# A change to a kernel

A Trainium2 kernel in raw Bass. Each change is traced through the code before it is run; then its result is given, and at the end why.

## The inputs

From the reference program:

~~~python
kernel_name = 'mk_gnn_resnorm_d4_gnn_r32_4e3367'
~~~

The reference program's inputs, by name, type and shape:

~~~text
x: float32 [3125, 128]
src: int32 [103125]
dst: int32 [103125]
edge_attr_32: float32 [103125, 32]
edge_type_50: int32 [103125]
L0_gnn_W: float32 [128, 128]
L0_gnn_att_src: float32 [4, 32]
L0_gnn_att_dst: float32 [4, 32]
L0_gnn_bias: float32 [128]
L0_gnn_bn_gamma: float32 [128]
L0_gnn_bn_beta: float32 [128]
L0_gnn_ln_gamma: float32 [128]
L0_gnn_ln_beta: float32 [128]
L0_gnn_res_W: float32 [128, 128]
L0_gnn_res_b: float32 [128]
L0_gnn_bnres_gamma: float32 [128]
L0_gnn_bnres_beta: float32 [128]
L1_gnn_W: float32 [128, 128]
L1_gnn_b: float32 [128]
L1_gnn_gamma: float32 [128]
L1_gnn_beta: float32 [128]
L2_gnn_bases: float32 [4, 128, 128]
L2_gnn_comps: float32 [50, 4]
L2_gnn_alpha: float32 [50, 1]
L3_gnn_W1: float32 [160, 256]
L3_gnn_b1: float32 [256]
L3_gnn_g1: float32 [256]
L3_gnn_be1: float32 [256]
L3_gnn_W2: float32 [256, 128]
L3_gnn_b2: float32 [128]
L3_gnn_Wu: float32 [256, 128]
L3_gnn_bu: float32 [128]
L3_gnn_gu: float32 [128]
L3_gnn_beu: float32 [128]
~~~

## The kernel

This version passes the check below. Parts that the changes do not touch are left out, as marked.

~~~python
from contextlib import ExitStack
import concourse.bass as bass
from concourse import mybir
F32 = mybir.dt.float32
BF16 = mybir.dt.bfloat16
F16 = mybir.dt.float16
I32 = mybir.dt.int32
ALU = mybir.AluOpType
ACT = mybir.ActivationFunctionType
AX_X = mybir.AxisListType.X
ENG = mybir.EngineType
P = 128
N, E, D = 3125, 103125, 128
HEADS, HC = 4, 32
EDIM, HID = 32, 256
REL, BASES = 50, 4
NT = -(-N // P)
LAST = N - (NT - 1) * P
NPAD = NT * P
# ... lines 20 to 23 left out
SPAD = SG * P
# ... lines 25 to 29 left out
GROUP = HALF
# ... lines 31 to 46 left out
ROW3 = EDGE3 + 1
NACC = 5
# ... lines 49 to 67 stand in the diff
        def sb(name, shape, dt=F32):
            return ctx.enter_context(nc.sbuf_tensor(name, shape, dt))
        def sem(name):
            return ctx.enter_context(nc.semaphore(name))
        events = {}
        def ev(name):
# ... lines 74 to 79 stand in the diff
        g_dram = nc.dram_tensor("g_dram", (P, SLOTS, D), F32, kind="Internal").ap()
        p_dram = nc.dram_tensor("p_dram", (NPAD, ROW3), F32, kind="Internal").ap()
        slot_dram = [nc.dram_tensor(f"slot_dram{k}", (SPAD, 1), I32, kind="Internal").ap() for k in range(5)]
        acc_dram = [nc.dram_tensor(f"acc_dram{k}", (ACC_ROWS, D), F32, kind="Internal").ap() for k in range(NACC)]
        X = sb("X", [P, NT, D])
        H = sb("H", [P, NT, D])
        ACCB = sb("ACCB", [P, NT * HID])
        T12 = sb("T12", [P, SPAD * 8])
        T1 = T12[:, 0:NT * D].rearrange("p (t f) -> p t f", f=D)
        T2 = T12[:, NT * D:2 * NT * D].rearrange("p (t f) -> p t f", f=D)
        ACC1 = ACCB[:, 0:NT * D].rearrange("p (t f) -> p t f", f=D)
        ACC1B = ACCB[:, NT * D:2 * NT * D].rearrange("p (t f) -> p t f", f=D)
        ACC3 = ACCB[:, 0:NT * HID].rearrange("p (t f) -> p t f", f=HID)
        ARENA = sb("ARENA", [P, SPAD * 21])
        def carve(buf, at, *dims):
            n = 1
            for d in dims:
                n *= d
            names = "abcd"[:len(dims)]
# ... lines 99 to 104 stand in the diff
        REST = [carve(T12, SPAD * 4 * k, SPAD, HEADS) for k in range(2)]
        DR, SR, TR, DL, HI, LO, VALID, FIRST = [carve(ARENA, SPAD * (12 + k), SG, P) for k in range(8)]
# ... lines 107 to 110 left out
        spread = ACCB[:, 0:6 * HALF * P].bitcast(BF16)
# ... lines 112 to 122 left out
        MT = carve(ACCB, 0, SPAD, HEADS)
        FIRSTC = T12[:, SPAD * 4:SPAD * 5]
# ... lines 125 to 127 left out
        COEF = carve(ARENA, 0, SPAD, BASES)
# ... lines 129 to 172 left out
        ident = sb("ident", [P, P])
# ... lines 174 to 176 left out
        ones = sb("ones", [P, 2])
        VEC = sb("VEC", [P, len(VECS), D])
        B1 = sb("B1", [P, EXT3])
        G1 = sb("G1", [P, HID])
# ... lines 181 to 186 stand in the diff
        bas = sb("bas", [P, BASES, D])
        coef = sb("coef", [REL, BASES + 1])
# ... lines 189 to 192 left out
        W2T = carve(ARENA, SPAD * 20, 2, D)
        W2U = carve(ARENA, SPAD * 20 + 2 * D, 2, D)
# ... lines 195 to 198 left out
        SMN = carve(T12, 2 * NT * D, 4, NT, 4)
# ... lines 200 to 203 left out
        stat = sb("stat", [P, 4, P])
# ... lines 205 to 208 left out
        jendi = carve(ACCB[:, 0:2 * ET].bitcast(I32), 0, 2, ET)
# ... lines 210 to 212 left out
        SS = sb("SS", [P, 4, RING3])
        GR = sb("GR", [P, RING, D])
# ... lines 215 to 221 stand in the diff
            return WIDE[:, b * 512:b * 512 + n]
        NODES = WIDE[:, 0:NT * D].rearrange("p (t f) -> p t f", f=D)
        IOTAP = bank(7, P)
        SUMS = WIDE[:, 0:POSITIONS * HID].rearrange("p (t f) -> p t f", f=HID)
        EXTP = WIDE[:, EXT_AT:EXT_AT + NT * EXC].rearrange("p (t f) -> p t f", f=EXC)
# ... lines 227 to 232 stand in the diff
            return v.unsqueeze(2).broadcast_to([P, v.shape[1], n])
        landed = [sem(f"gather_landed{q}") for q in range(RING)]
        attr_landed = [sem(f"attr_landed{q}") for q in range(RING)]
        l1_landed = landed + [sem(f"gather_landed{q}") for q in range(RING, LRING)]
        weights_loaded = sem("weights_loaded")
# ... lines 238 to 245 stand in the diff
            def __call__(self, ins):
                ins.then_inc(self.s, 1)
# ... lines 248 to 274 left out
        def place_registers(engine, i, q, row):
            return nc.values_load_multi_w_load_instructions(
                places[0:1, row, bass.ds(i * RING3 + q, MS)], engines=[engine], min_val=0,
                max_val=NT - 1 if row == 1 else POSITIONS - 1,
                skip_runtime_bounds_check_because="the slot table is clamped to the node tiles when it is made")[1]
        def tile_registers(engine, i, ahead=0, step=RING, n=RING):
            return nc.values_load_multi_w_load_instructions(
                ttab[0:1, 1, bass.ds(i * step + ahead, n)], engines=[engine], min_val=0, max_val=NT - 1,
                skip_runtime_bounds_check_because="the slot table is clamped to the node tiles when it is made")[1]
        @block.sync
        def _(sp):
# ... lines 286 to 295 stand in the diff
                 (W2s[:, :, :], W2.rearrange("(k p) f -> p k f", p=P)),
                 (Wus[:, :, :], Wu.rearrange("(k p) f -> p k f", p=P)),
                 (B1[:, 0:HID], b1.partition_broadcast(P)), (G1[:, :], g1.partition_broadcast(P)),
                 (BE1[:, :], be1.partition_broadcast(P)), (b2c[:, :], b2.unsqueeze(1))]
            w += [(VEC[:, k, :], vec[name].partition_broadcast(P)) for k, name in enumerate(VECS)]
            assert len(w) == WLOADS
            for dst, s in w:
                sp.dma_start(dst, s).then_inc(weights_loaded, 16)
            sp.wait_ge(stage_done, STAGE["slots_made"])
            for k in range(2):
                sp.dma_start(slot_dram[k].rearrange("(g p) a -> p (g a)", p=P), sloti[:, k, :]).then_inc(ev("slots_stored"), 16)
# ... lines 307 to 312 stand in the diff
                sp.dma_start(slot_dram[k].rearrange("(g p) a -> p (g a)", p=P), sloti[:, k, :]).then_inc(ev("slots_stored"), 16)
            sp.wait_ge(ev("slots_stored"), 80)
            sp.wait_ge(stage_done, STAGE["rows_made"])
# ... lines 316 to 320 left out
            with sp.Fori(0, ITER) as i:
                for h in range(2):
                    for q in range(h * HALF, (h + 1) * HALF):
# ... lines 324 to 329 stand in the diff
            for k in range(NACC):
                sp.dma_start(acc_dram[k].rearrange("(t p) f -> p t f", p=P),
                             carve(T12, 0, NT + 1, D)).then_inc(ev("acc_zero_stored"), 16)
            sp.wait_ge(stage_done, STAGE["l1_ready"])
# ... lines 334 to 339 left out
            sp.wait_ge(stage_done, STAGE["l2_mixes_done"])
            sp.wait_ge(ev("l2_gathered"), SLOTS + 3 + MS)
            for k, dst in enumerate([T1, T2, ACC1, ACC1B, H[:, :, :]]):
                sp.dma_start(dst, acc_dram[k][0:NPAD, :].rearrange("(t p) f -> p t f", p=P)).then_inc(ev("acc_loaded"), 16)
            sp.wait_ge(stage_done, STAGE["p_made"])
            store_nodes(p_dram, PN).then_inc(ev("p_stored"), 16)
            sp.wait_ge(stage_done, STAGE["l3_ready"])
# ... lines 347 to 359 left out
            sp.wait_ge(stage_done, STAGE["out_made"])
            sp.dma_start(out[0:(NT - 1) * P, :].rearrange("(t p) f -> p t f", p=P), X[:, 0:NT - 1, :]).then_inc(ev("out_stored"), 16)
            sp.dma_start(out[(NT - 1) * P:N, :], X[0:LAST, NT - 1, :]).then_inc(ev("out_stored"), 16)
            sp.wait_ge(ev("out_stored"), 32)
        @block.gpsimd
        def _(pool):
# ... lines 366 to 373 left out
            pool.wait_ge(stage_done, STAGE["slots_made"])
# ... lines 375 to 398 left out
            pool.wait_ge(stage_done, STAGE["scatter_rows_made"])
# ... lines 400 to 409 left out
            pool.sem_inc(ev("scatters_done"), 1)
            pool.wait_ge(stage_done, STAGE["x3_made"])
# ... lines 412 to 424 left out
        def _(pe):
            def transpose_nodes(tile):
                for t in range(NT):
                    last = pe.transpose(NODES[:, t, :], tile[:, t, :], ident[:, :])
                return last
            def project(tile_t, w):
# ... lines 431 to 444 stand in the diff
                last = pe.matmul(WIDE[:, a:a + n], ones[0:1, 0:1].broadcast_to([1, P]), jend[0:1, 0, a:a + n], start=True, stop=True)
            last.then_inc(ev("ends_spread"), 1)
            pe.wait_ge(ev("x_loaded"), 32)
# ... lines 448 to 457 stand in the diff
                    pe.wait_ge(ev("column_copied"), n - 2)
                for g in range(SG):
                    last = pe.transpose(WIDE[:, b * 512 + g * P:b * 512 + (g + 1) * P], arr[:, g, :], ident[:, :])
                last.then_inc(ev("column_turned"), 1)
            pe.wait_ge(stage_done, STAGE["base_scale"])
            pe.matmul(bank(7, 2), ones[0:1, 0:1].broadcast_to([1, P]), wsum[0:1, 2:4], start=True, stop=True).then_inc(ev("base_scale_spread"), 1)
            pe.wait_ge(stage_done, STAGE["a_zeros"])
# ... lines 465 to 481 left out
            pe.wait_ge(stage_done, STAGE["edge_values"])
# ... lines 483 to 489 left out
            pe.wait_ge(stage_done, STAGE["slot_max_made"])
# ... lines 491 to 498 left out
            pe.wait_ge(stage_done, STAGE["carries_made"])
# ... lines 500 to 504 left out
            pe.wait_ge(stage_done, STAGE["max_made"])
# ... lines 506 to 521 left out
            pe.sem_inc(ev("l0_sums"), LONG)
            def l0_sum(i, g):
# ... lines 524 to 526 left out
                pe.wait_ge(ev("l0_messages"), i * LONG + g + 2)
                for k in range(GROUP):
                    q = g * GROUP + k
                    t = bass.ds(ts[k], 1)
                    pe.matmul(NODES[:, t, :].rearrange("p a b -> p (a b)"), OH01[:, h * HALF + k, :], GX[:, q, :],
# ... lines 532 to 534 left out
                              start=False, stop=False, skip_group_check=True)
                    last = pe.matmul(DEGP, LOA0[:, h, k, :], HIA0[:, h, k, :], start=False, stop=False,
# ... lines 537 to 549 stand in the diff
            project(T1, W1Ts[:, :]).then_inc(ev("l1_h"), 1)
            pe.wait_ge(stage_done, STAGE["l1_ready"])
            clear_nodes().then_inc(ev("l1_cleared"), 1)
            pe.wait_ge(ev("l1_cleared"), 1)
            pe.sem_inc(ev("l1_sums"), 2)
            pe.sem_inc(ev("l1_types_turned"), 2)
            pe.sem_inc(ev("l1_coefs"), 2)
# ... lines 557 to 584 left out
            pe.wait_ge(stage_done, STAGE["l2_scaled"])
            transpose_nodes(T1).then_inc(ev("nodes_turned"), 1)
            pe.wait_ge(ev("nodes_turned_copied"), 4)
# ... lines 588 to 592 left out
            pe.wait_ge(stage_done, STAGE["l2_y_parts"])
            pe.sem_inc(ev("l2_turned"), MS)
            pe.sem_inc(ev("l2_gathered"), MS)
            pe.sem_inc(ev("l2_summed"), MS)
            def turn(j, q):
                pe.wait_ge(ev("l2_onehot"), j + 1)
                pe.wait_ge(ev("l2_turned_copied"), j + 1)
                turned = bank(7, P).bitcast(F16)
# ... lines 601 to 627 left out
            pe.wait_ge(stage_done, STAGE["x3_made"])
            transpose_nodes(X).then_inc(ev("nodes_turned"), 1)
            pe.wait_ge(ev("nodes_turned_copied"), 5)
            pe.wait_ge(stage_done, STAGE["l3_w1_centered"])
# ... lines 632 to 644 left out
            pe.wait_ge(stage_done, STAGE["l3_w1_ready"])
            for t in range(NT):
                if t >= 4:
                    pe.wait_ge(ev("l3_p_copied"), t - 3)
                pe.matmul(bank(t % 4, EXT3), T1[:, t, :], W1xs[:, :], start=True, stop=True).then_inc(ev("l3_p"), 1)
# ... lines 650 to 659 left out
            project(T1, Wus[:, 0, :]).then_inc(ev("l3_xu"), 1)
            pe.sem_inc(ev("l3_sums"), 2 * MS)
            pe.sem_inc(ev("l3_edge_part"), RING)
# ... lines 663 to 680 left out
            pe.wait_ge(stage_done, STAGE["l3_ready"])
# ... lines 682 to 690 left out
            for n, src in enumerate((ACC3[:, :, 0:D], ACC3[:, :, D:2 * D])):
                transpose_nodes(src).then_inc(ev("l3_turned"), 1)
                pe.wait_ge(ev("l3_turned_copied"), n + 1)
            for t in range(NT):
                pe.matmul(NODES[:, t, :], T1[:, t, :], W2U[:, 0, :], start=True, stop=False)
                last = pe.matmul(NODES[:, t, :], T2[:, t, :], W2U[:, 1, :], start=False, stop=True)
            last.then_inc(ev("l3_u"), 1)
        @block.scalar
        def _(act):
            link = Chain(act, act_step)
            devs = [0]
# ... lines 702 to 713 stand in the diff
                act.wait_ge(var_ready, devs[0])
# ... lines 715 to 725 stand in the diff
            def a_rows(i, b):
                act.wait_ge(ev("a_onehot"), i * ABUFS + b + 1)
# ... lines 728 to 730 left out
            def a_stage(i, b):
                ts = tile_registers(ENG.Activation, i, b * HALF, ABUFS * HALF, HALF)
                for k in range(HALF):
                    last = copy(ADNS[:, b, k, :, :], ADNB[:, :, bass.ds(ts[k], 1), :].rearrange("p c a b -> p c (a b)"))
# ... lines 735 to 752 left out
            act.wait_ge(stage_done, STAGE["ex_argument"])
            act.activation(EXF[:, :, 0:HEADS], EXF[:, :, 0:HEADS], ACT.Exp).then_inc(ev("ex"), 1)
            act.wait_ge(ev("ex"), 1)
            copy(EXB[:, :, 0:4], EXF[:, :, 0:HEADS]).then_inc(ev("ex_part"), 1)
            act.wait_ge(ev("ex_rest"), 1)
            copy(EXB[:, :, 12:16], REST[0]).then_inc(ev("ex_part"), 1)
            act.wait_ge(ev("ex_rest"), 2)
            copy(EXB[:, :, 8:12], REST[1]).then_inc(ev("ex_part"), 1)
            def l0_cast(i, g):
                h = g % 2
                act.wait_ge(ev("l0_onehot"), i * LONG + g + 1)
                copy(OHB[:, h, :, :], OH01[:, h * HALF:(h + 1) * HALF, :]).then_inc(ev("l0_onehot_cast"), 1)
# ... lines 765 to 768 left out
                              ).then_inc(ev(f"l0_loaded{g}"), 16)
                l0_cast(i, g)
# ... lines 771 to 781 stand in the diff
            copy(T1, NODES).then_inc(ev("nodes_turned_copied"), 1)
            act.sem_inc(ev("l1_coefs_copied"), 1)
            with act.Fori(0, ITER) as i:
                for h in range(2):
# ... lines 786 to 788 left out
                    copy(OTT[:, h, :, :].rearrange("p k e -> p (k e)"), LASTB[:, 0:HALF * P // 2].bitcast(BF16)
# ... lines 790 to 796 left out
            act.wait_ge(ev("nodes_turned"), 4)
            copy(T2, NODES).then_inc(ev("nodes_turned_copied"), 1)
            for t in range(NT):
                act.wait_ge(ev("l2_y"), t + 1)
                copy(YP[0][:, t, :], bank(t % 4)).then_inc(ev("l2_y_high"), 1)
            act.sem_inc(ev("l2_turned_copied"), 1)
            act.sem_inc(ev("l2_sum_copied"), 2)
            def copy_turned(j, q):
# ... lines 805 to 807 left out
                copy(OT2[:, q % MS, :, :].rearrange("p a b -> p (a b)"), bank(7, P).bitcast(F16)).then_inc(ev("l2_turned_copied"), 1)
            def mix_first(j, q):
                act.wait_ge(ev("l2_gathered"), j + 1 + MS)
                act.wait_ge(ev("l2_summed"), j + 1)
                for b in (1, 0):
                    last = act.activation(MSG2[:, b, q % MS, :], bank(q % MS)[:, b * D:(b + 1) * D], ACT.Copy,
                                          scale=COEF[:, bass.ds(j, 1), b:b + 1].rearrange("p a b -> p (a b)"))
# ... lines 815 to 817 left out
            act.wait_ge(stage_done, STAGE["l2_coef_tail"])
# ... lines 819 to 822 left out
            with act.Fori(0, ITER) as i:
                for q in range(RING):
# ... lines 825 to 828 left out
                    copy(GR[:, q, :], bank(5 + q % 2, D)).then_inc(ev("l2_sum_copied"), 1)
                    copy_turned(j + 4, q + 4)
            normalise(X)
            act.wait_ge(ev("nodes_turned"), 5)
            copy(T1, NODES).then_inc(ev("nodes_turned_copied"), 1)
# ... lines 834 to 836 left out
            copy(W1ET.rearrange("p k f -> p (k f)"), bank(2, 2 * EDIM)).then_inc(ev("w1t_copied"), 1)
# ... lines 838 to 844 left out
            copy(W2T.rearrange("p k f -> p (k f)"), WIDE[:, 0:2 * P]).then_inc(ev("w2t_copied"), 1)
            act.wait_ge(ev("w2u"), 1)
            link(copy(W2U.rearrange("p k f -> p (k f)"), WIDE[:, 0:2 * P]))
            copy(B2U[:, :], WIDE[:, 2 * P:3 * P]).then_inc(ev("w2u_copied"), 1)
            act.sem_inc(ev("l3_gelu"), MS)
            act.sem_inc(ev("l3_sums_copied"), BANKS3 - 1)
# ... lines 851 to 867 left out
            act.wait_ge(stage_done, STAGE["l3_ready"])
# ... lines 869 to 874 left out
            copy(ACC3[:, NT - 1, :], SUMS[:, (NT - 1) % BANKS3 * 2 + (NT - 1) // BANKS3 % 2, :]).then_inc(ev("l3_sums_copied"), 1)
            for n, dst in enumerate((T1, T2)):
                act.wait_ge(ev("l3_turned"), n + 1)
                copy(dst, NODES).then_inc(ev("l3_turned_copied"), 1)
            normalise(T1)
            act.wait_ge(stage_done, STAGE["u_normed"])
            act.activation(T1, T1, ACT.Gelu).then_inc(ev("u_gelu"), 1)
            normalise(X)
# ... lines 883 to 889 stand in the diff
                v.sem_inc(stage_done, 1)
            def tt(out, a, b, op):
                return v.tensor_tensor(out, a, b, op)
            def ts1(out, a, s, op, s2=None, op2=None):
                if op2 is None:
                    return v.tensor_scalar(out, a, s, None, op)
                return v.tensor_scalar(out, a, s, s2, op, op2)
            def inverse_deviation(n):
# ... lines 898 to 905 stand in the diff
                    last = v.bn_aggr(out=mean_var[:, t, :], in_=row_stats[:, t, :])
                link(last)
                link(ts1(stat[:, 1, 0:NT], mean_var[:, :, 1], EPS, ALU.add))
                v.sem_inc(var_ready, 1)
                inverse_deviation(NT)
# ... lines 911 to 917 stand in the diff
                v.wait_ge(ev("ln_normed"), normed[0])
# ... lines 919 to 943 stand in the diff
            v.memset(X[:, NT - 1, :], 0.0).then_inc(ev("padding_zero"), 1)
            link(v.memset(ones[:, :], 1.0))
            v.wait_ge(ev("iotas"), 4)
            link(ts1(ident[:, :], iota[:, :], pcol[:, 0:1], ALU.is_equal))
            link(ts1(identb[:, :], iota[:, :], pcol[:, 0:1], ALU.is_equal))
            link(v.tensor_copy(identh[:, :], ident[:, :]))
            link(ts1(tri[:, :], iota[:, :], pcol[:, 0:1], ALU.is_lt))
            link(ts1(trashcol[:, 0:1], pcol[:, :], float(TRASH), ALU.add))
            link(ts1(trashcol[:, 1:2], pcol[:, :], float(TRASH - NPAD // 2), ALU.add))
# ... lines 953 to 970 left out
            for tile, place in ((1, 3), (4, 5)):
# ... lines 972 to 976 left out
                link(v.scalar_tensor_tensor(out=slots[:, place, :], in0=fives, scalar=-float(BANKS3), in1=slots[:, tile, :],
                                            op0=ALU.mult, op1=ALU.add))
                link(v.scalar_tensor_tensor(out=slots[:, place, :], in0=slots[:, place, :], scalar=2.0, in1=fives,
                                            op0=ALU.mult, op1=ALU.add))
                for n in (2, 4):
# ... lines 982 to 987 stand in the diff
            link(v.tensor_reduce(wsum[:, 0:1], flat_bases, AX_X, ALU.max))
            link(v.tensor_reduce(wsum[:, 1:2], flat_bases, AX_X, ALU.min))
            link(v.scalar_tensor_tensor(out=wsum[:, 0:1], in0=wsum[:, 1:2], scalar=-1.0, in1=wsum[:, 0:1], op0=ALU.mult, op1=ALU.max))
# ... lines 991 to 996 stand in the diff
            made("att_made")
# ... lines 998 to 1025 left out
            for part in range(3):
                link(v.tensor_copy(coefb[:, part, :], coef[:, 0:BASES]))
                if part < 2:
                    link(tt(coef[:, 0:BASES], coef[:, 0:BASES], coefb[:, part, :], ALU.subtract))
            link(v.memset(zerob[:, :], 0.0))
            for part in range(3):
# ... lines 1032 to 1037 stand in the diff
            v.wait_ge(ev("column_copied"), 5)
            link(ts1(SRC[:, :], SRC[:, :], -float(NPAD // 2), ALU.add))
            v.sem_inc(ev("a_onehot"), ABUFS)
            v.sem_inc(ev("a_picked"), 2)
# ... lines 1042 to 1050 left out
            def a_pick(i, b):
# ... lines 1052 to 1054 left out
                tt(PICK, bank(h)[:, 0:HALF * NT * HEADS].rearrange("p (k t c) -> p k t c", k=HALF, c=HEADS),
                   HIA[:, b, :, :].unsqueeze(3).broadcast_to([P, HALF, NT, HEADS]), ALU.mult).then_inc(ev("a_masked"), 1)
                v.wait_ge(ev("a_masked"), n + 1)
                v.tensor_reduce(AS[:, bass.ds(n * HALF, HALF), :], PICK.rearrange("p k t c -> p k c t"),
                                AX_X, ALU.add).then_inc(ev("a_picked"), 1)
# ... lines 1060 to 1088 left out
            for n, row in enumerate((R_FM, R_LM, R_FD, R_LD)):
# ... lines 1090 to 1092 left out
                v.sem_inc(ev("end_row_copied"), 1)
# ... lines 1094 to 1123 left out
            for n in range(HEADS + 1):
                v.wait_ge(ev("max_turned"), n + 1)
                b = (n % 2) * 1024
                dst = MT[:, :, n] if n < HEADS else FIRSTC
                link(v.tensor_copy(dst, WIDE[:, b:b + SPAD]))
                v.sem_inc(ev("max_copied"), 1)
# ... lines 1130 to 1139 left out
            v.sem_inc(ev("ex_rest"), 1)
# ... lines 1141 to 1143 left out
            v.sem_inc(ev("ex_rest"), 1)
# ... lines 1145 to 1148 left out
            v.sem_inc(ev("l0_messages"), 1)
            def l0_messages(i, g):
                at = i * LRING + g * GROUP
                h = g % 2
                column = [P, GROUP, P]
# ... lines 1154 to 1163 left out
                tt(messages, messages,
                   EXF[:, bass.ds(at, GROUP), 0:HEADS].unsqueeze(3).broadcast_to([P, GROUP, HEADS, HC]),
                   ALU.mult).then_inc(ev("l0_messages"), 1)
# ... lines 1167 to 1179 left out
            link(leaky(SMN[:, 2, :, :], SMN[:, 2, :, :]))
            link(tt(SMN[:, 3, :, :], ADN[:, :, 4:8], ADN[:, :, 0:4], ALU.add))
            link(leaky(SMN[:, 3, :, :], SMN[:, 3, :, :]))
            link(tt(SMN[:, 0, :, :], SMN[:, 3, :, :], SMN[:, 2, :, :], ALU.subtract))
            made("loop_argument")
            v.wait_ge(ev("loop_ex"), 1)
            link(tt(SMN[:, 2, :, :], EXT[:, :, 0:HEADS], EXL, ALU.add))
            link(v.reciprocal(SMN[:, 3, :, :], SMN[:, 2, :, :]))
            by_head = [P, NT, HEADS, HC]
# ... lines 1189 to 1203 stand in the diff
            link(ts1(stat[:, 1, 0:NT], DIS[:, 1, :], 1.0, ALU.add))
            link(ts1(stat[:, 1, NT:2 * NT], DIS[:, 1, :], 1.0, ALU.max))
            link(ts1(HAS[:, :], DIS[:, 1, :], 0.0, ALU.is_gt))
            v.sem_inc(var_ready, 1)
            inverse_deviation(2 * NT)
            link(v.tensor_copy(DIS[:, 0, :], stat[:, 3, 0:NT]))
            link(tt(DIS[:, 1, :], stat[:, 3, NT:2 * NT], HAS[:, :], ALU.mult))
            v.wait_ge(ev("l1_h"), 1)
            link(tt(H[:, :, :], NODES, over_tiles(V("b_l1")), ALU.add))
# ... lines 1213 to 1217 left out
            v.sem_inc(ev("l1_repeats"), 2 * HALF)
# ... lines 1219 to 1263 left out
            for t in range(NT):
                v.wait_ge(ev("l2_y_high"), t + 1)
                tt(YP[1][:, t, :], bank(t % 4), YP[0][:, t, :], ALU.subtract).then_inc(ev("l2_y_copied"), 1)
# ... lines 1267 to 1270 left out
            v.sem_inc(ev("l2_equal"), MS)
            v.sem_inc(ev("l2_mixed"), MS)
# ... lines 1273 to 1324 left out
            for lo, hi in ((0, NT // 2), (NT // 2, NT)):
                v.wait_ge(ev("l3_p_squared"), hi)
# ... lines 1327 to 1330 left out
            link(tt(H[:, :, :], NODES, over_tiles(V("bu")), ALU.add))
            v.sem_inc(ev("l3_added"), EDGE_BANKS)
# ... lines 1333 to 1339 left out
            def inverse(i, q, n):
                b, c = i * 2 + q // BATCH3, q % RING3
                size = BATCH3 if not isinstance(i, int) else min(BATCH3, SLOTS - (i * RING3 + q))
                part = slice(c, c + size)
# ... lines 1344 to 1373 left out
            def onehots(i, q):
                g = i * (RING3 // MS) + q // MS
                v.wait_ge(ev("l3_sums"), g * MS + MS)
                tt(OHX[:, q // MS % 2, :, :], IOTAP.unsqueeze(1).broadcast_to([P, MS, P]),
                   DLC[:, bass.ds(i * RING3 + q, MS)].unsqueeze(2).broadcast_to([P, MS, P]), ALU.is_equal).then_inc(ev("l3_onehot"), 1)
# ... lines 1379 to 1406 left out
            v.sem_inc(ev("l3_sums_ready"), 1)
# ... lines 1408 to 1420 left out
def kernel(**inputs):
# ... lines 1422 to 1426 left out
    def feed(name, a):
        a = np.ascontiguousarray(a)
        arrays[name] = a
        return nc.dram_tensor(name, a.shape, mybir.dt.from_np(a.dtype), kind="ExternalInput").ap()
# ... lines 1431 to 1439 left out
    args = dict(
# ... lines 1441 to 1445 left out
        W0=feed("in_w0", g["L0_gnn_W"]),
        resW=feed("in_res_w", g["L0_gnn_res_W"]),
        vec={k: feed("in_" + k, g[s].reshape(D)) for k, s in vec_from.items()},
        W1T=feed("in_l1_w", g["L1_gnn_W"].T),
# ... lines 1450 to 1465 left out
~~~

## The check

Each version is built for the chip and then run in the instruction-level simulator with its race detector on. The run must end, and the outputs must be finite and agree with the reference within bounds. A version can fail by a data race, a semaphore race, a deadlock, NaN or inf, wrong values, a read of memory that it has not written, or a refusal by the build. The simulator fills memory that was never written with NaN and refuses most reads of bytes that still belong to an earlier tile. The race detector takes semaphore waits and drains, with what follows from them, as order. Queue order serves between TensorE's matmuls and transposes, except in the row-tile case below; on another engine it does not order a compute instruction's write after an earlier compute instruction's read, whatever the distance. It also counts as data races, when nothing orders them, two engines on one PSUM bank and 32-partition quadrant, reads included; two matmuls from different row tiles of one tiling mode into one bank and quadrant; and two Pool instructions in which different Q7 cores both read or both write the same 16 partitions, the cores being counted from each operand's start partition. A wait on an engine's compute instruction covers its earlier compute instructions. Most reads of SBUF or PSUM bytes last written under another tensor's name are refused, padding included.

## Change 1, to the kernel above

~~~diff
--- before.py
+++ after.py
@@ -49,19 +49,25 @@
 TRASH = NPAD
 ACC_ROWS = NPAD + P
 BIG = 1e30
-LN_SPLIT, BN_SPLIT = 13, 15
+LN_SPLIT, LN_SPLIT_PSUM = 13, 12
 EXC = 3 * 2 * HEADS + 2
 EXT_AT = 7 * 512 - 14 * EXC
 DEG_AT = EXT_AT + NT * EXC
 assert NT * D <= EXT_AT and DEG_AT + NT <= 8 * 512
 EPS = 1e-5
-STAGES = ["slots_made", "base_max", "att_made", "rows_made", "base_scale", "a_zeros", "edge_values",
-          "slot_max_made", "carries_made", "max_made", "ex_argument", "loop_argument", "x1_made", "h1_made",
+STAGES = ["slots_made", "base_max", "h0_copied", "att_made", "rows_made", "base_scale", "a_zeros", "edge_values",
+          "slot_max_made", "carries_made", "max_made", "ex_argument", "loop_argument", "gat_scaled0", "gat_scaled1", "gat_scaled2", "gat_normed0", "gat_normed1", "x1_made", "h1_made",
           "l1_ready", "scatter_rows_made", "l2_scaled", "l2_y_parts", "l2_coef_tail", "l2_mixes_done",
           "x3_made", "l3_w1_centered", "l3_w1_ready", "p_made", "l3_ready", "u_normed", "out_made"]
 STAGE = {name: n + 1 for n, name in enumerate(STAGES)}
-VECS = ["att_src", "att_dst", "bias", "bn_g", "bn_b", "ln_g", "ln_b", "res_b", "bnres_g", "bnres_b",
-        "b_l1", "g_l1", "be_l1", "bu", "gu", "beu"]
+VECS = ["att_src", "att_dst", "ln_g", "b_l1", "g_l1", "be_l1", "bu", "gu", "beu"]
+COLS = ["bias", "bn_g", "bn_b", "ln_b", "res_b", "bnres_g", "bnres_b"]
+CHUNK = 125
+CHUNKS = N // CHUNK
+NBANKS = -(-NT * P // 512)
+HALVES = (0, 3 * 512), (3 * 512, NT * P)
+THIRDS = (0, 8), (8, 16), (16, NT)
+assert CHUNKS * CHUNK == N and D == P
 def gnn_stack(nc, x, src_t, dst_t, typ_t, attr_t, W0, resW, vec, W1T, bases, comps, alpha, W1x, W1e, b1, g1, be1,
               W2, b2, Wu, out):
     with ExitStack() as ctx:
@@ -74,6 +80,7 @@
             if name not in events:
                 events[name] = sem(name)
             return events[name]
+        res_dram = nc.dram_tensor("res_dram", (NPAD, D), F32, kind="Internal").ap()
         h_dram = nc.dram_tensor("h_dram", (NPAD, D), F32, kind="Internal").ap()
         pairs_dram = nc.dram_tensor("pairs_dram", (SPAD * 2 * P,), BF16, kind="Internal").ap()
         src_rows_dram = nc.dram_tensor("src_rows_dram", (SPAD * P,), F16, kind="Internal").ap()
@@ -99,6 +106,10 @@
             return buf[:, at:at + n].rearrange("p (" + " ".join(names) + ") -> p " + " ".join(names),
                                                **dict(zip(names[1:], dims[1:])))
         AS = carve(ARENA, 0, SPAD, 4)
+        REST_T = ARENA[:, 0:NT * P]
+        RES = carve(ARENA, NT * P, NT, D)
+        XT = ACCB[:, NT * D:2 * NT * D]
+        GATT = ACCB[:, 0:NT * P]
         ADAS = carve(ARENA, SPAD * 4, SPAD, 8)
         EXF = carve(ARENA, SPAD * 13, SPAD, 2 * HEADS)
         EXB = carve(ARENA[:, 0:SPAD * EXC // 2].bitcast(BF16), 0, SPAD, EXC)
@@ -181,6 +192,8 @@
         BE1 = sb("BE1", [P, HID])
         b2c = sb("b2c", [P, 1])
         B2U = sb("B2U", [P, D])
+        COL = sb("COL", [P, len(COLS)])
+        fcol = sb("fcol", [P, 3])
         W0s = sb("W0s", [P, D])
         resWs = sb("resWs", [P, D])
         W1Ts = sb("W1Ts", [P, D])
@@ -215,7 +228,6 @@
         A3 = GR[:, :, :]
         row_stats = carve(GR[:, :, :].rearrange("p a b -> p (a b)"), 0, NT, 6)
         mean_var = carve(GR[:, :, :].rearrange("p a b -> p (a b)"), NT * 6, NT, 2)
-        whole_tiles_sum = stat[:, 2, :]
         WIDE = ctx.enter_context(nc.psum_tensor("WIDE", [P, 8 * 512], F32))
         LASTB = WIDE[:, 7 * 512:8 * 512]
         def bank(b, n=512):
@@ -227,6 +239,12 @@
         DEGP = WIDE[:, DEG_AT:DEG_AT + NT]
         def V(name):
             return VEC[:, VECS.index(name), :]
+        def column(name):
+            n = COLS.index(name)
+            return COL[:, n:n + 1]
+        def banks_of(tile):
+            return [(b, tile[:, b * 512:min((b + 1) * 512, NT * P)], WIDE[:, b * 512:min((b + 1) * 512, NT * P)])
+                    for b in range(NBANKS)]
         def over_tiles(v):
             return v.unsqueeze(1).broadcast_to([P, NT, v.shape[-1]])
         def over_features(v, n=D):
@@ -238,8 +256,8 @@
         stage_done = sem("stage_done")
         dve_step, act_step = sem("dve_step"), sem("act_step")
         var_ready, dev_ready = sem("var_ready"), sem("dev_ready")
-        bn_in, bn_sums = sem("bn_in"), sem("bn_sums")
-        WLOADS = 14 + len(VECS)
+        WLOADS = 12 + len(VECS)
+        FIRST_LOADS = 2 + len(COLS)
         class Chain:
             def __init__(self, eng, s):
                 self.eng, self.s, self.n = eng, s, 0
@@ -286,10 +304,14 @@
             def store_nodes(table, tile):
                 return sp.dma_start(table.rearrange("(t p) f -> p t f", p=P), tile)
             sp.dma_start(jendi[0:1, 0, :], dst_t[:, P - 1:P].rearrange("t a -> a t")).then_inc(ev("ends_loaded"), 16)
+            sp.dma_start(resWs[:, :], resW).then_inc(ev("first_loaded"), 16)
+            sp.dma_start(W0s[:, :], W0).then_inc(ev("first_loaded"), 16)
             sp.wait_ge(ev("padding_zero"), 1)
             sp.dma_start(X[:, 0:NT - 1, :], x[0:(NT - 1) * P, :].rearrange("(t p) f -> p t f", p=P)).then_inc(ev("x_loaded"), 16)
             sp.dma_start(X[0:LAST, NT - 1, :], x[(NT - 1) * P:N, :]).then_inc(ev("x_loaded"), 16)
-            w = [(W0s[:, :], W0), (resWs[:, :], resW), (W1Ts[:, :], W1T),
+            for k, name in enumerate(COLS):
+                sp.dma_start(COL[:, k:k + 1], vec[name].unsqueeze(1)).then_inc(ev("first_loaded"), 16)
+            w = [(W1Ts[:, :], W1T),
                  (bas[:, :, :], bases.rearrange("b d f -> d b f")),
                  (coef[:, 0:BASES], comps), (coef[:, BASES:BASES + 1], alpha),
                  (W1xs[:, 0:HID], W1x), (W1es[0:EDIM, 0:HID], W1e),
@@ -307,6 +329,8 @@
             sp.wait_ge(ev("slots_stored"), 32)
             for k in range(2):
                 sp.dma_start(ttab[0:1, k, :], slot_dram[k].rearrange("s a -> a s")).then_inc(ev("slots_loaded"), 16)
+            sp.wait_ge(ev("nodes_turned_copied"), 2)
+            store_nodes(res_dram, RES).then_inc(ev("res_stored"), 16)
             sp.wait_ge(stage_done, STAGE["att_made"])
             store_nodes(h_dram, H[:, :, :]).then_inc(ev("h0_stored"), 16)
             for k in range(2, 5):
@@ -324,6 +348,9 @@
                         sp.wait_ge(landed[q], i * 16 + 16)
                     sp.dma_start(g_dram[:, bass.ds(i * RING + h * HALF, HALF), :], GR[:, h * HALF:(h + 1) * HALF, :]
                                  ).then_inc(ev(f"g_stored{h}"), 16)
+            sp.wait_ge(ev("l0_messages"), 1)
+            sp.wait_ge(ev("res_stored"), 16)
+            sp.dma_start(T2, res_dram.rearrange("(t p) f -> p t f", p=P)).then_inc(ev("res_stored"), 16)
             sp.wait_ge(stage_done, STAGE["h1_made"])
             store_nodes(h_dram, H[:, :, :]).then_inc(ev("h1_stored"), 16)
             sp.wait_ge(ev("zeros_made"), 1)
@@ -431,14 +458,6 @@
                 for t in range(NT):
                     last = pe.matmul(NODES[:, t, :], tile_t[:, t, :], w, start=True, stop=True)
                 return last
-            def node_sums(tile, n):
-                pe.wait_ge(bn_in, 2 * n - 1)
-                for t in range(BN_SPLIT, NT - 1):
-                    pe.matmul(bank(7, D), ones[:, 0:1].broadcast_to([P, P]), tile[:, t, :], start=(t == BN_SPLIT), stop=False)
-                pe.matmul(bank(7, D), ones[0:LAST, 0:1].broadcast_to([LAST, P]), tile[0:LAST, NT - 1, :], start=False, stop=False)
-                pe.wait_ge(bn_in, 2 * n)
-                last = pe.matmul(bank(7, D), ones[:, 0:1].broadcast_to([P, P]), whole_tiles_sum, start=False, stop=True)
-                last.then_inc(bn_sums, 1)
             pe.wait_ge(ev("ends_made"), 1)
             for a in range(0, ET, 512):
                 n = min(512, ET - a)
@@ -448,10 +467,18 @@
             pe.wait_ge(stage_done, STAGE["slots_made"])
             transpose_nodes(X).then_inc(ev("nodes_turned"), 1)
             pe.wait_ge(ev("nodes_turned_copied"), 1)
-            pe.wait_ge(weights_loaded, 16 * WLOADS)
+            pe.wait_ge(ev("first_loaded"), 16 * FIRST_LOADS)
+            for b, part, place in banks_of(XT):
+                pe.matmul(place, resWs[:, :], part, start=True, stop=True).then_inc(ev("bn_turned"), 1)
+            pe.wait_ge(ev("bn_copied"), NBANKS)
             project(ACC1B, W0s[:, :]).then_inc(ev("l0_h"), 1)
             pe.wait_ge(stage_done, STAGE["base_max"])
             pe.transpose(bank(7, P)[0:1, :], wsum[:, 0:1], ident[:, :]).then_inc(ev("base_max_turned"), 1)
+            pe.wait_ge(stage_done, STAGE["h0_copied"])
+            for t in range(NT):
+                last = pe.transpose(NODES[:, t, :], REST_T[:, t * P:(t + 1) * P], ident[:, :])
+            last.then_inc(ev("nodes_turned"), 1)
+            pe.wait_ge(ev("nodes_turned_copied"), 2)
             for n, (arr, b) in enumerate([(DL, 2), (SR, 4), (TR, 0), (HI, 2), (LO, 4)]):
                 pe.wait_ge(stage_done, STAGE["rows_made"])
                 if n >= 3:
@@ -537,13 +564,18 @@
                                      skip_group_check=True)
                 last.then_inc(ev("l0_sums"), 1)
             by_groups(pe, l0_sum)
-            node_sums(T1, 1)
-            transpose_nodes(X).then_inc(ev("nodes_turned"), 1)
-            node_sums(T1, 2)
-            pe.wait_ge(ev("nodes_turned_copied"), 2)
-            project(ACC1, resWs[:, :]).then_inc(ev("l0_res"), 1)
-            node_sums(H, 3)
-            node_sums(H, 4)
+            for n, (lo, hi) in enumerate(THIRDS):
+                pe.wait_ge(stage_done, STAGE[f"gat_scaled{n}"])
+                for t in range(lo, hi):
+                    turned = pe.transpose(NODES[:, t, :], T1[:, t, :], ident[:, :])
+                    if t % 4 == 3 or t == NT - 1:
+                        turned.then_inc(ev("bn_turned"), 1)
+            for n, (lo, hi) in enumerate(HALVES):
+                pe.wait_ge(stage_done, STAGE[f"gat_normed{n}"])
+                for t in range(lo // P, hi // P):
+                    turned = pe.transpose(NODES[:, t, :], GATT[:, t * P:(t + 1) * P], ident[:, :])
+                    if t % 4 == 3 or t == NT - 1:
+                        turned.then_inc(ev("gat_back"), 1)
             pe.wait_ge(stage_done, STAGE["x1_made"])
             transpose_nodes(X).then_inc(ev("nodes_turned"), 1)
             pe.wait_ge(ev("nodes_turned_copied"), 3)
@@ -702,12 +734,13 @@
             def copy(dst, src):
                 return act.activation(dst, src, ACT.Copy)
             normed = [0]
-            def normalise(tile):
+            def normalise(tile, source=None, split=LN_SPLIT):
+                source = tile if source is None else source
                 deviation(NT)
                 normed[0] += 1
                 act.wait_ge(ev("ln_scaled"), normed[0])
-                for t in range(LN_SPLIT, NT):
-                    last = act.activation(tile[:, t, :], tile[:, t, :], ACT.Identity, bias=stat[:, 0, t:t + 1], scale=stat[:, 3, t:t + 1])
+                for t in range(split, NT):
+                    last = act.activation(tile[:, t, :], source[:, t, :], ACT.Identity, bias=stat[:, 0, t:t + 1], scale=stat[:, 3, t:t + 1])
                 last.then_inc(ev("ln_normed"), 1)
             def deviation(n):
                 devs[0] += 1
@@ -715,11 +748,19 @@
                 act.activation(stat[:, 2, 0:n], stat[:, 1, 0:n], ACT.Sqrt).then_inc(dev_ready, 1)
             act.wait_ge(ev("nodes_turned"), 1)
             copy(ACC1B, NODES).then_inc(ev("nodes_turned_copied"), 1)
+            act.wait_ge(ev("first_loaded"), 16 * FIRST_LOADS)
+            for b, part, place in banks_of(REST_T):
+                act.wait_ge(ev("bn_turned"), b + 1)
+                act.activation(part, place, ACT.Identity, bias=column("res_b")).then_inc(ev("bn_copied"), 1)
+            deviation(1)
+            act.wait_ge(ev("nodes_turned"), 2)
+            copy(RES, NODES).then_inc(ev("nodes_turned_copied"), 1)
             for n, (dst, b) in enumerate([(DLC[:, :], 2), (SRC[:, :], 4), (TYC[:, :], 0), (HIC[:, :], 2), (LOC[:, :], 4)]):
                 act.wait_ge(ev("column_turned"), n + 1)
                 if n == 1:
                     link(copy(SRCI[:, :], WIDE[:, b * 512:b * 512 + SPAD]))
                 copy(dst, WIDE[:, b * 512:b * 512 + SPAD]).then_inc(ev("column_copied"), 1)
+            act.wait_ge(ev("res_stored"), 16)
             act.sem_inc(ev("a_adas_copied"), 2)
             act.wait_ge(ev("rows_stored"), 48)
             act.wait_ge(stage_done, STAGE["a_zeros"])
@@ -771,11 +812,11 @@
             by_groups(act, l0_load)
             act.wait_ge(stage_done, STAGE["loop_argument"])
             act.activation(SMN[:, 1, :, :], SMN[:, 0, :, :], ACT.Exp).then_inc(ev("loop_ex"), 1)
-            act.wait_ge(ev("nodes_turned"), 2)
-            copy(ACC1, NODES).then_inc(ev("nodes_turned_copied"), 1)
-            deviation(D)
-            normalise(T1)
-            deviation(D)
+            for b, part, place in banks_of(GATT):
+                act.wait_ge(ev("bn_turned"), NBANKS + b + 1)
+                act.activation(part, place, ACT.Identity, bias=column("bias")).then_inc(ev("bn_copied"), 1)
+            deviation(1)
+            normalise(T1, NODES, LN_SPLIT_PSUM)
             normalise(X)
             deviation(2 * NT)
             act.wait_ge(ev("nodes_turned"), 3)
@@ -883,7 +924,7 @@
         @block.vector
         def _(v):
             link = Chain(v, dve_step)
-            devs, bns, stages, normed = [0], [0], [], [0]
+            devs, stages, normed = [0], [], [0]
             def made(name):
                 assert name == STAGES[len(stages)]
                 stages.append(name)
@@ -898,8 +939,10 @@
                 devs[0] += 1
                 v.wait_ge(dev_ready, devs[0])
                 link(v.reciprocal(stat[:, 3, 0:n], stat[:, 2, 0:n]))
-            def layer_norm(dst, src):
+            def layer_norm(dst, src, split=LN_SPLIT, bank_ready=None):
                 for t in range(NT):
+                    if bank_ready is not None and t % 4 == 0:
+                        v.wait_ge(bank_ready, t // 4 + 1)
                     last = v.bn_stats(out=row_stats[:, t, :], in_=src[:, t, :])
                 link(last)
                 for t in range(NT):
@@ -911,7 +954,7 @@
                 link(v.scalar_tensor_tensor(out=stat[:, 0, 0:NT], in0=mean_var[:, :, 0], scalar=-1.0, in1=stat[:, 3, 0:NT],
                                             op0=ALU.mult, op1=ALU.mult))
                 v.sem_inc(ev("ln_scaled"), 1)
-                for t in range(LN_SPLIT):
+                for t in range(split):
                     last = ts1(dst[:, t, :], src[:, t, :], mean_var[:, t, 0:1], ALU.subtract, stat[:, 3, t:t + 1], ALU.mult)
                 link(last)
                 normed[0] += 1
@@ -919,25 +962,20 @@
             def affine(tile, gain, shift):
                 link(tt(tile, tile, over_tiles(gain), ALU.mult))
                 link(tt(tile, tile, over_tiles(shift), ALU.add))
-            def batch_norm(tile, squares, gain, shift):
-                v.sem_inc(bn_in, 1)
-                link(v.tensor_reduce(whole_tiles_sum, tile[:, 0:BN_SPLIT, :].rearrange("p t f -> p f t"), AX_X, ALU.add))
-                v.sem_inc(bn_in, 1)
-                v.wait_ge(bn_sums, bns[0] + 1)
-                link(ts1(stat[:, 0, :], bank(7, D), 1.0 / N, ALU.mult))
-                link(tt(squares, tile, over_tiles(stat[:, 0, :]), ALU.subtract))
-                link(tt(tile, squares, squares, ALU.mult))
-                v.sem_inc(bn_in, 1)
-                link(v.tensor_reduce(whole_tiles_sum, tile[:, 0:BN_SPLIT, :].rearrange("p t f -> p f t"), AX_X, ALU.add))
-                v.sem_inc(bn_in, 1)
-                v.wait_ge(bn_sums, bns[0] + 2)
-                bns[0] += 2
-                link(ts1(stat[:, 1, :], bank(7, D), 1.0 / N, ALU.mult, EPS, ALU.add))
+            def batch_norm_coefs(turned, copied, gain, shift):
+                for c in range(CHUNKS):
+                    v.wait_ge(ev("bn_copied"), copied + (c * CHUNK + CHUNK - 1) // 512 + 1)
+                    last = v.bn_stats(out=row_stats[:, c, :], in_=turned[:, c * CHUNK:(c + 1) * CHUNK])
+                link(last)
+                link(v.bn_aggr(out=mean_var[:, 0, :], in_=row_stats.rearrange("p t s -> p (t s)")))
+                link(ts1(stat[:, 1, 0:1], mean_var[:, 0, 1:2], EPS, ALU.add))
                 v.sem_inc(var_ready, 1)
-                inverse_deviation(D)
-                link(tt(stat[:, 3, :], stat[:, 3, :], gain, ALU.mult))
-                link(tt(tile, squares, over_tiles(stat[:, 3, :]), ALU.mult))
-                link(tt(tile, tile, over_tiles(shift), ALU.add))
+                inverse_deviation(1)
+                link(tt(fcol[:, 0:1], stat[:, 3, 0:1], gain, ALU.mult))
+                link(v.scalar_tensor_tensor(out=fcol[:, 1:2], in0=mean_var[:, 0, 0:1], scalar=fcol[:, 0:1], in1=shift,
+                                            op0=ALU.mult, op1=ALU.subtract))
+            def batch_norm_part(part):
+                return ts1(part, part, fcol[:, 0:1], ALU.mult, fcol[:, 1:2], ALU.subtract)
             def leaky(out, z):
                 return v.scalar_tensor_tensor(out=out, in0=z, scalar=0.2, in1=z, op0=ALU.mult, op1=ALU.max)
             link(v.memset(W1es[:, :], 0.0))
@@ -982,6 +1020,10 @@
                     link(ts1(stat[:, 1, 0:SG], fives, float(n), ALU.is_ge, -2.0, ALU.mult))
                     link(tt(slots[:, place, :], slots[:, place, :], stat[:, 1, 0:SG], ALU.add))
             link(v.tensor_copy(sloti[:, 2:5, :], slots[:, 3:6, :]))
+            v.wait_ge(ev("first_loaded"), 16 * FIRST_LOADS)
+            link(tt(fcol[:, 2:3], column("bnres_b"), column("ln_b"), ALU.add))
+            batch_norm_coefs(REST_T, 0, column("bnres_g"), fcol[:, 2:3])
+            link(batch_norm_part(REST_T))
             v.wait_ge(weights_loaded, 16 * WLOADS)
             link(ts1(coef[:, 0:BASES], coef[:, 0:BASES], coef[:, BASES:BASES + 1], ALU.mult))
             flat_bases = bas[:, :, :].rearrange("p b f -> p (b f)")
@@ -991,6 +1033,7 @@
             made("base_max")
             v.wait_ge(ev("l0_h"), 1)
             link(v.tensor_copy(H[:, :, :], NODES))
+            made("h0_copied")
             for n, (name, lo) in enumerate((("att_dst", 0), ("att_src", 4))):
                 link(tt(ACC1, H[:, :, :], over_tiles(V(name)), ALU.mult))
                 link(v.tensor_reduce(ADN[:, :, lo:lo + 4], ACC1.rearrange("p t (h c) -> p t h c", h=HEADS), AX_X, ALU.add))
@@ -1032,6 +1075,7 @@
                 link(v.tensor_copy(ADNB[:, part], ADN[:, :, :] if part == 0 else EXT[:, :, 0:8]))
                 if part < 2:
                     link(tt(EXT[:, :, 0:8], ADN[:, :, :] if part == 0 else EXT[:, :, 0:8], ADNB[:, part], ALU.subtract))
+            v.wait_ge(ev("res_stored"), 16)
             link(v.memset(AS[:, SLOTS:SPAD, :], 0.0))
             link(v.memset(ADAS[:, SLOTS:SPAD, :], 0.0))
             made("a_zeros")
@@ -1189,15 +1233,18 @@
             T1H, HH = T1.rearrange("p t (h c) -> p t h c", h=HEADS), H[:, :, :].rearrange("p t (h c) -> p t h c", h=HEADS)
             link(tt(T1H, HH, EXL.unsqueeze(3).broadcast_to(by_head), ALU.mult))
             link(tt(T1, T1, NODES, ALU.add))
-            link(tt(T1H, T1H, SMN[:, 3, :, :].unsqueeze(3).broadcast_to(by_head), ALU.mult))
-            link(tt(T1, T1, over_tiles(V("bias")), ALU.add))
-            batch_norm(T1, T2, V("bn_g"), V("bn_b"))
-            layer_norm(T1, T1)
-            affine(T1, V("ln_g"), V("ln_b"))
-            v.wait_ge(ev("l0_res"), 1)
-            link(tt(H[:, :, :], NODES, over_tiles(V("res_b")), ALU.add))
-            batch_norm(H[:, :, :], T2, V("bnres_g"), V("bnres_b"))
-            link(tt(T1, T1, H[:, :, :], ALU.add))
+            for n, (lo, hi) in enumerate(THIRDS):
+                link(tt(T1H[:, lo:hi], T1H[:, lo:hi], SMN[:, 3, lo:hi, :].unsqueeze(3).broadcast_to([P, hi - lo, HEADS, HC]),
+                        ALU.mult))
+                made(f"gat_scaled{n}")
+            batch_norm_coefs(GATT, NBANKS, column("bn_g"), column("bn_b"))
+            for n, (lo, hi) in enumerate(HALVES):
+                link(batch_norm_part(GATT[:, lo:hi]))
+                made(f"gat_normed{n}")
+            layer_norm(T1, NODES, LN_SPLIT_PSUM, ev("gat_back"))
+            link(tt(T1, T1, over_tiles(V("ln_g")), ALU.mult))
+            v.wait_ge(ev("res_stored"), 32)
+            link(tt(T1, T1, T2, ALU.add))
             link(v.scalar_tensor_tensor(out=X[:, :, :], in0=T1, scalar=0.0, in1=X[:, :, :], op0=ALU.max, op1=ALU.add))
             layer_norm(X, X)
             made("x1_made")
~~~

### Trace

1. Hunks in order.
- Constants: LN_SPLIT_PSUM=12, six new stages, VECS cut to 9, COLS (7), CHUNK=125, CHUNKS=25, NBANKS=7, HALVES, THIRDS.
- New res_dram; views REST_T, RES (ARENA), XT, GATT (ACCB); new COL, fcol; whole_tiles_sum, bn_in and bn_sums removed.
- WLOADS=12+9, FIRST_LOADS=9.
- Sync: first_loaded DMAs, store of RES, load of T2, semaphore res_stored.
- PE: residual matmuls (bn_turned), REST_T transposes, GAT transposes forward and back (gat_back); node_sums removed.
- ScalarE: `normalise` gets a source and a split; bias copies (bn_copied), RES copy, res_stored wait.
- VectorE: chunked bn_stats, batch_norm_part, layer_norm from PSUM, thirds and halves.

2. Numbers. N=3125 gives NT=25, LAST=53, NT*P=3200. NBANKS=ceil(3200/512)=7; the last piece is columns 3072 to 3200. CHUNKS*CHUNK=3125. row_stats has 25 rows of 6, so c=0..24 fits. mean_var starts at 150, just after it.

3. Load counts. W0s, resWs and seven COL columns make 9 DMAs on first_loaded, and every wait is for 144, the full total, so no partial sum can meet it. `w` loses two entries and VECS seven; 14+16 becomes 12+9. Does PE use W1Ts without its removed weights_loaded wait? VectorE still does `v.wait_ge(weights_loaded, 16 * WLOADS)` before `made("base_max")`, and PE waits on base_max. Closed. ScalarE inherits the order through column_turned.

4. Residual matmul. XT is ACC1B, the copy of transposed X: [feature, t*128+p]. `pe.matmul(place, resWs[:, :], part` gives resWs.T @ XT, [out feature, node], which is (X resW) transposed. Bank b is read by ScalarE after bn_turned >= b+1 while PE writes b+1: different banks. At b=0, 3 and 6 the waits are 1, 4 and 7. PE's `project` into NODES waits bn_copied 7. Closed by that wait.

5. Residual statistics. Chunk c waits (125c+124)//512+1: c=0 gives 1, c=12 gives 1624//512+1=4, c=24 gives 7. Padding columns 3125 to 3199 are left out of the statistics. bn_aggr now takes 25 records of 6, of odd-length chunks; the Trainium skill does not describe the record format. All chunks have equal length, so even a plain combination across chunks is balanced. fcol[1] = mean*s - shift and the part computes x*s - fcol[1]: the right affine. shift is bnres_b + ln_b, which replaces the dropped ln_b addition. The pointer scalars are fp32 SBUF columns, legal by the Trainium skill's VectorE page (same dtype for both).

6. Early handshake: can it deadlock? ScalarE does `deviation(1)` after seven copies; VectorE reaches var_ready after those copies. PE waits bn_copied, projects, then base_max, then h0_copied; VectorE makes base_max, waits l0_h, copies H, makes h0_copied. Then PE transposes REST_T, ScalarE copies RES, and PE goes on. Sync's `nodes_turned_copied, 2` needs, of Sync's own DMAs, only loads issued earlier. No cycle among printed lines. The stage names follow STAGES: slots_made, base_max, h0_copied, att_made.

7. PSUM at h0_copied. VectorE's H copy is linked before the stage, so PE overwriting NODES is ordered. VectorE next reads only bank 7 (base max); NODES is banks 0 to 6. Column transposes into banks 2, 4, 0 follow `nodes_turned_copied, 2`. Closed.

8. ARENA reuse. REST_T and RES cover 0 to 6400; AS covers SPAD*4 floats and ADAS the next SPAD*8; DR and later start at SPAD*12. SPAD is at least 806 since E/128 exceeds 805, so SPAD*12 is at least 9672 and the two views stay below DR. VectorE waits res_stored 16 before its AS/ADAS memsets; ScalarE waits 16 before its first ADAS allowance. PE's read of REST_T precedes the RES copy and so the store. Other carvings in ARENA are in left-out lines.

9. res_stored. The first DMA takes it to 16; the second is issued only after Sync's own wait for 16. So 16 means the store landed, even if the second DMA's early increments come at once, and 32 means both landed. No mixed meeting.

10. T2 load. T2 is T12 3200 to 6400, overlapping REST and FIRSTC. Sync waits `l0_messages >= 1`, the VectorE sem_inc after ex_rest 2. Does that cover ScalarE's `copy(EXB[:, :, 8:12], REST[1])`? The four lines between ex_rest and that sem_inc are left out, as are the L0 working views, so this stays open. Later printed users: T1 is 0 to 3200 and SMN starts at 6400, so neither touches T2. VectorE reads it after `res_stored, 32`. The old squares use of T2 is gone.

11. GAT forward. The three scaled parts cover tiles 0-7, 8-15, 16-24; each multiply is linked before its stage. PE increments at t=3, 7, 11, 15, 19, 23, 24: seven, taking bn_turned to 14. ScalarE waits 8 to 14. Was NODES still being read? `tt(T1, T1, NODES)` is linked before the first stage. EXTP reaches into bank 6, but EXT is already consumed before. GATT overwrites ACCB; PE's bn_turned follows all its l0 sums and VectorE's stages, so earlier readers are covered.

12. GAT back. batch_norm_coefs waits up to bn_copied 14, so ScalarE has left all seven banks before gat_normed0. HALVES split at 1536 is tile 12, a bank edge. gat_back rises at 3, 7, 11, then 15, 19, 23, 24: seven. layer_norm waits t//4+1: t=0 is 1, t=12 is 4, t=24 is 7. VectorE reads a finished bank while PE fills the next.

13. Two readers of PSUM. The PSUM page says reads by two engines on one bank and quadrant collide. VectorE applies tiles 0-11, banks 0-2; ScalarE applies 12-24, banks 3-6. With the old 13, tile 12 in bank 3 would be shared; LN_SPLIT_PSUM=12 avoids it. VectorE's bn_stats reads are linked before ln_scaled. Closed.

14. Same-engine hazards. row_stats, mean_var, stat and fcol are rewritten only after linked readers. The deviation sequence is 1, 1, layer norm, layer norm, 2*NT on both engines. The nodes_turned numbering stays 1, 2, 3. GR's reuse in the GAT phase matches where layer_norm used it before, after all groups were consumed; the early use precedes h0_stored.

15. Space and removals. VEC shrinks by 3584 bytes per partition; COL and fcol add 40 bytes before padding. Net semaphores rise by two.

16. Weighing: no fault on the printed lines. The riskiest new access is the T2 load, whose guard is `sp.wait_ge(ev("l0_messages"), 1)`, with the ex_part order unseen; next is shared PSUM reading, closed by split 12. The forecast is a pass, with a data race on T12 the likeliest alternative.

Verdict before the run: it passes the check (chance of passing: 75 in 100).

### Result

The version passed the check. It also gave the right result on a Trainium2 chip.

## Why change 1 passed

A near version failed with a data race:

~~~text
RaceCondition: Single-core race (core 0)
WRITE(ARENA) without proper synchronization with prior op READ(ARENA) that updates res_stored to 16, but this WRITE only waited on res_stored >= 0. The prior op is SDMA packets on HWDGE queue of SP (qSPDynamicHW) engines 0,1,2,3,4,5,6,7,8,9,10,11,12,13,14,15 (#37 on engine 0).
Prior Instruction I-93 :  SP DMACopy wait:S[nodes_turned_copied]>=2 out=[dt.float32@res_dram_set:[[128, 128], [16384, 25], [1, 128]]] in=[dt.float32@ARENA_set+3200:[[18816, 128], [128, 25], [1, 128]]] queue=qSPDynamicHW mode=Copy oob_is_err=True cce_op=AluOpType.bypass single_packet=False ant_dge_precooked=True  update:S[res_stored]+=16
[cut]
~~~

From that version to this one:

~~~diff
--- before.py
+++ after.py
@@ -1076,4 +1076,5 @@
                 if part < 2:
                     link(tt(EXT[:, :, 0:8], ADN[:, :, :] if part == 0 else EXT[:, :, 0:8], ADNB[:, part], ALU.subtract))
+            v.wait_ge(ev("res_stored"), 16)
             link(v.memset(AS[:, SLOTS:SPAD, :], 0.0))
             link(v.memset(ADAS[:, SLOTS:SPAD, :], 0.0))
~~~

The riskiest point is the reuse of ARENA while SP still stores `RES` to DRAM. `RES` is `carve(ARENA, NT * P, NT, D)`, floats 3200 to 6400. The message prints a partition step of 18816, which is SPAD*21, so SPAD is 896 and `AS` covers floats 0 to 3584. `v.memset(AS[:, SLOTS:SPAD, :], 0.0)` therefore ends at 3584. With at least 806 slots it starts at 3224 or later, inside `RES`. The `ADAS` memset starts at 10032 or later, clear of it.

The near version lacked VectorE's `v.wait_ge(ev("res_stored"), 16)`. Its message names the SP copy from `ARENA_set+3200`, which updates `res_stored` to 16, and a WRITE that "only waited on res_stored >= 0". The cut text does not name that write; it is likely the `AS` memset.

VectorE's printed wait on `column_copied` stands after the memsets, and it would not cover the store in any case: SP waits only for `nodes_turned_copied` 2, and the DMA runs on its own. ScalarE's `act.wait_ge(ev("res_stored"), 16)` comes after the column copies and guards its own later work.

The rule comes from the message, and the Trainium skill's DMA page supports it: only the full completion increment shows that a DMA is finished.

The trace in hindsight. The forecast was right. Step 8 decided it: "VectorE waits res_stored 16 before its AS/ADAS memsets". It named the line that the near version lacks, though it did not work out that only the `AS` memset meets `RES`. Step 9 holds too: the second DMA on `res_stored` is issued only after the first reached 16.

Step 10 left the order of the `T2` load against the last read of `REST[1]` open; the pass settles it for the checker. Steps 8 and 10 also left ARENA carvings and L0 views to lines left out, and step 14's account of GR's reuse rests partly on such lines without saying so.

To carry over. When a change places a DMA source in a buffer that is reused later, compute the float range of each later write, small tail memsets included, and check that its engine waits for the DMA's full count, itself or through a chain of other engines' waits.
